# A change to a kernel

A Trainium2 kernel in raw Bass. Each change is traced through the code before it is run; then its result is given, and at the end why.

## The inputs

From the reference program:

~~~python
kernel_name = 'mk_rec_standalone_d1_rec_r8_4e9ec5'
~~~

The reference program's inputs, by name, type and shape:

~~~text
r_price: float32 [2048, 1]
r_user_id: int32 [2048, 1]
r_item_id: int32 [2048, 1]
r_age: int32 [2048, 1]
r_gender: int32 [2048, 1]
r_city: int32 [2048, 1]
r_category: int32 [2048, 1]
r_brand: int32 [2048, 1]
r_hour: int32 [2048, 1]
r_device: int32 [2048, 1]
L0_rec_emb_user: float32 [12500, 16]
L0_rec_emb_item: float32 [6250, 16]
L0_rec_emb_age: float32 [10, 8]
L0_rec_emb_gender: float32 [3, 4]
L0_rec_emb_city: float32 [100, 8]
L0_rec_emb_category: float32 [50, 8]
L0_rec_emb_brand: float32 [1000, 8]
L0_rec_emb_hour: float32 [24, 4]
L0_rec_emb_device: float32 [5, 4]
L0_rec_w_dense: float32 [19943]
L0_rec_b_dense: float32 []
L0_rec_fm_v: float32 [19943, 16]
L0_rec_W1: float32 [77, 256]
L0_rec_b1: float32 [256]
L0_rec_W2: float32 [256, 128]
L0_rec_b2: float32 [128]
L0_rec_W3: float32 [128, 64]
L0_rec_b3: float32 [64]
L0_rec_Wo: float32 [64, 1]
L0_rec_bo: float32 [1]
~~~

## The kernel

This version passes the check below. Parts that the changes do not touch are left out, as marked.

~~~python
import numpy as np
import concourse.bass as bass
from concourse import mybir
from contextlib import ExitStack
P = 128
BATCH = 2048
TILES = BATCH // P
NAMES = ["user", "item", "age", "gender", "city", "category", "brand", "hour", "device"]
VOCABS = [12500, 6250, 10, 3, 100, 50, 1000, 24, 5]
DIMS = [16, 16, 8, 4, 8, 8, 8, 4, 4]
E = 16
NFEAT = len(NAMES)
NF = sum(VOCABS) + 1
OFFSET = [sum(VOCABS[:i]) for i in range(NFEAT)]
REC = 2 * E + 1
BRAND = NAMES.index("brand")
SMALL = [f for f in range(2, NFEAT) if f != BRAND]
TINY = [NAMES.index("age"), NAMES.index("gender"), NAMES.index("device")]
TINY_ROWS = max(VOCABS[f] for f in TINY)
SLOT_FEATS = TINY + [f for f in SMALL if f not in TINY] + [BRAND]
SMALL_EMB = sum(DIMS[f] for f in SMALL)
SMALL_COLS = SMALL_EMB + E + 1
CHUNK_A = {NAMES.index("city"): 0, NAMES.index("hour"): VOCABS[NAMES.index("city")]}
TINY_AT = VOCABS[NAMES.index("category")]
CHUNK_B = {NAMES.index("category"): 0} | {f: TINY_AT + i * TINY_ROWS for i, f in enumerate(TINY)}
ROWS_A = sum(VOCABS[f] for f in CHUNK_A)
ROWS_B = TINY_AT + len(TINY) * TINY_ROWS
BRAND_DIM = DIMS[BRAND]
BRAND_COLS = BRAND_DIM + E + 1
BLOCK = 8
BLOCK_SHIFT = 3
TAB_COLS = 2 * SMALL_COLS + BLOCK * BRAND_COLS
MACH = E + 1
COL_DEEP = MACH
COL_ITEM = REC
COL_ITEM_MACH = COL_ITEM + E
# ... lines 37 to 40 left out
DEEP = COL_BRAND_MACH - COL_DEEP
Z_COLS = COL_BRAND_MACH + MACH
H1, H2, H3 = 256, 128, 64
PAIR = 2
# ... lines 45 to 52 stand in the diff
C_SLOTV = C_IOTA + BLOCK
C_SLOTV1 = C_SLOTV + 1
C_CMP = C_SLOTV1 + 1
C_COLS = C_CMP + 3
PB1 = C_COLS
PB2, PB3, PWO = PB1 + 2, PB1 + 3, PB1 + 4
# ... lines 59 to 68 stand in the diff
    NS = len(SLOT_FEATS)
    with ExitStack() as ctx:
        def sb(name, shape, dt=fp32):
            return ctx.enter_context(nc.sbuf_tensor(name, shape, dt))
        def ps(name, shape):
# ... lines 74 to 82 stand in the diff
        w_sb = sb("w_sb", [P, W_COLS])
        w1s = w_sb[0:DEEP, 0:H1]
        w2s = w_sb[:, H1:H1 + 2 * H2].rearrange("p (c n) -> p c n", c=2)
        w3s = w_sb[:, H1 + 2 * H2:W_COLS]
# ... lines 87 to 92 stand in the diff
        pos = sb("pos", [P, NFEAT, TILES])
        low_ok = sb("low_ok", [P, NFEAT, TILES])
        valid = sb("valid", [P, NFEAT, TILES])
        same = sb("same", [P, NFEAT - 1, NFEAT - 1, TILES])
        dup = sb("dup", [P, NFEAT - 1, TILES])
        kept = sb("kept", [P, TILES, 2])
        bneg = sb("bneg", [P, TILES])
        bsum = sb("bsum", [P, TILES])
        bclip = sb("bclip", [P, TILES], i32)
        blow = sb("blow", [P, TILES], i32)
        bmask = sb("bmask", [P, TILES, BLOCK])
        below = sb("below", [P, NFEAT - 2, TILES])
        above = sb("above", [P, NFEAT - 2, TILES])
# ... lines 106 to 117 stand in the diff
        rest = [sb(f"rest{k}", [P, TAB_COLS]) for k in range(2)]
        prs = sb("prs", [P, TILES])
        prsq = sb("prsq", [P, TILES])
        prq = sb("prq", [P, TILES])
# ... lines 122 to 125 left out
        Z = sb("Z", [P, TILES, Z_COLS])
        XT = sb("XT", [DEEP, BATCH])
        h1 = sb("h1", [P, 2, BATCH])
        h2 = sb("h2", [P, BATCH])
        h3 = sb("h3", [2 * H3, GROUPS, P])
        bprod = sb("bprod", [P, 2, PAIR, BLOCK, BRAND_COLS])
# ... lines 132 to 135 left out
        S = sb("S", [P, TILES, E + 1])
# ... lines 137 to 141 left out
        gidx = sb("gidx", [P, NFEAT], i32)
# ... lines 143 to 147 left out
        gsumsq = sb("gsumsq", [P, E])
        gs = sb("gs", [P, 1])
        psF = [ps(f"psF{i}", [P, 512]) for i in range(2)]
        psX = ps("psX", [P, 512])
# ... lines 152 to 159 stand in the diff
            return slice(STARTS[g] * P, (STARTS[g] + SIZES[g]) * P)
        def brand_ps(g):
            return psF[g % 2][:, 0:SIZES[g] * BLOCK * BRAND_COLS]
# ... lines 163 to 187 stand in the diff
        front_done = sem("front_done")
        brand_ready = sem("brand_ready")
        front_read = sem("front_read")
        small_read = sem("small_read")
# ... lines 192 to 201 left out
        gidx_ready = sem("gidx_ready")
        grow_in = sem("grow_in")
        pool_turn = sem("pool_turn")
        gdve_done = sem("gdve_done")
# ... lines 206 to 228 stand in the diff
        @block.gpsimd
        def _(pool):
            nc.gpsimd.memset(ident[:, :], 0.0).then_inc(ident0, 1)
            nc.gpsimd.memset(ones[:, :], 1.0).then_inc(ones_ready, 1)
            pool.wait_ge(ident0, 1)
            nc.gpsimd.affine_select(out=ident[:, :], in_=ident[:, :], compare_op=ALU.not_equal, fill=1.0, base=0,
                                    pattern=[[-1, P]], channel_multiplier=1).then_inc(ident_ready, 1)
# ... lines 236 to 246 stand in the diff
            with pool.If(outside_found > 0):
                with pool.Fori(0, TILES) as t:
                    pool.wait_ge(gidx_ready, t + 1)
                    pool.sem_inc(pool_turn, 1)
                    for f in range(NFEAT):
                        pool.indirect_dma_start(
                            out=grow[:, f, :], out_offset=None, in_=user_rec,
                            in_offset=bass.IndirectOffsetOnAxis(ap=gidx[:, f:f + 1], axis=0),
                        ).then_inc(grow_in, 16)
# ... lines 256 to 273 stand in the diff
                               small_ps(g)[:, :, 0:SMALL_EMB]).then_inc(small_read, 1)
            def xt_copy(g):
                act.wait_ge(xt_done, g + 1)
                nc.scalar.copy(XT[:, tokens(g)], psX[0:DEEP, 0:SIZES[g] * P]).then_inc(xt_ready, 1)
            def h1_relu(g, c):
                act.wait_ge(h1_done, 2 * g + c + 1)
                nc.scalar.activation(h1[:, c, tokens(g)], psH1[c][:, 0:SIZES[g] * P], ACT.Relu,
                                     bias=par[:, PB1 + c:PB1 + c + 1]).then_inc((h1a_ready, h1b_ready)[c], 1)
            def h2_relu(g):
                act.wait_ge(h2_done, g + 1)
                nc.scalar.activation(h2[:, tokens(g)], psH2[:, 0:SIZES[g] * P], ACT.Relu,
                                     bias=par[:, PB2:PB2 + 1]).then_inc(h2_ready, 1)
            def h3_relu(g):
                act.wait_ge(h3_done, g + 1)
                n = SIZES[g] * H3
                nc.scalar.activation(h3[0:n, g, :], psH3[0:n, 0:P], ACT.Relu,
                                     bias=par[0:n, PB3:PB3 + 1]).then_inc(h3_ready, 1)
            small_embeddings(0)
            for g in range(GROUPS + 1):
                if g < GROUPS:
# ... lines 294 to 296 left out
                if g + 1 < GROUPS:
                    small_embeddings(g + 1)
                if g < GROUPS:
                    h1_relu(g, 0)
                    if g < GROUPS - 1:
# ... lines 302 to 305 left out
        def _(dve):
            done = [0]
            def mark(ins):
                ins.then_inc(dve_done, 1)
                done[0] += 1
                return done[0]
            def bt(ap, n):
                return ap.unsqueeze(2).to_broadcast([ap.shape[0], ap.shape[1], n])
# ... lines 314 to 341 stand in the diff
            sv = small_tab[:, :, SMALL_EMB:SMALL_EMB + E]
            bv = brand_tab[:, :, BRAND_DIM:BRAND_DIM + E]
            mark(nc.vector.tensor_tensor(tsq[:, 0:2, :], sv, sv, ALU.mult))
            m = mark(nc.vector.tensor_tensor(tsq[:, 2:2 + BLOCK, :], bv, bv, ALU.mult))
            dve.wait_ge(dve_done, m)
            m = mark(nc.vector.reduce_sum(tsum[:, :], tsq[:, :, :], AX))
            dve.wait_ge(dve_done, m)
            sl = small_tab[:, :, SMALL_COLS - 1]
            bl = brand_tab[:, :, BRAND_COLS - 1]
            mark(nc.vector.scalar_tensor_tensor(out=sl, in0=tsum[:, 0:2], scalar=-0.5, in1=sl,
# ... lines 352 to 376 stand in the diff
                m = mark(nc.vector.tensor_tensor(above[:, :, :], small_ids, bt(cst[:, C_VOC + 2:C_VOC + NFEAT], TILES),
                                                 ALU.is_ge))
                dve.wait_ge(dve_done, m)
                mark(nc.vector.tensor_tensor(pos[:, :, :], pq[:, :, :], wrap[:, :, :], ALU.add))
                m = mark(nc.vector.tensor_tensor(outside[:, :, :], below[:, :, :], above[:, :, :], ALU.max))
                dve.wait_ge(dve_done, m)
                nc.vector.reduce_max(anyout[:, :], outside[:, :, :].rearrange("p f t -> p (f t)"), AX)\
                    .then_inc(anyout_ready, 1)
                mark(nc.vector.tensor_scalar(low_ok[:, :, :], pos[:, :, :], 0.0, None, ALU.is_ge))
                def compare(f):
                    n = NFEAT - 1 - f
                    return mark(nc.vector.tensor_tensor(same[:, f, 0:n, :], pos[:, f + 1:NFEAT, :],
                                                        pos[:, f:f + 1, :].to_broadcast([P, n, TILES]), ALU.is_equal))
                return compare(0), compare(1)
            def weights_of_rows(m):
# ... lines 392 to 394 left out
                def weight(f):
                    return mark(nc.vector.scalar_tensor_tensor(out=kept[:, :, f], in0=dup[:, f, :], scalar=0.0,
                                                               in1=valid[:, f, :], op0=ALU.is_equal, op1=ALU.mult))
                dve.wait_ge(dve_done, m)
                mark(nc.vector.scalar_tensor_tensor(out=valid[:, :, :], in0=pos[:, :, :], scalar=float(NF - 2),
                                                    in1=low_ok[:, :, :], op0=ALU.is_le, op1=ALU.mult))
                duplicated(0)
                m = duplicated(1)
                dve.wait_ge(dve_done, m)
                weight(0)
                return weight(1)
            def price_terms():
                vl = lastb[:, 0:E]
                mark(nc.vector.tensor_scalar(prs[:, :], pr[:, :], 0.001, None, ALU.mult))
                mark(nc.vector.tensor_tensor(vlsq[:, :], vl, vl, ALU.mult))
                m = mark(nc.vector.tensor_tensor(bsc[:, :], lastb[:, E + 1:E + 2], lastb[:, E + 2:E + 3], ALU.add))
                dve.wait_ge(dve_done, m)
                mark(nc.vector.tensor_tensor(base[:, :, :], bt(prs[:, :], E + 1),
                                             lastb[:, 0:E + 1].unsqueeze(1).to_broadcast([P, TILES, E + 1]), ALU.mult))
                mark(nc.vector.tensor_tensor(prsq[:, :], prs[:, :], prs[:, :], ALU.mult))
                m = mark(nc.vector.reduce_sum(vlq[:, :], vlsq[:, :], AX))
                dve.wait_ge(dve_done, m)
                m = mark(nc.vector.tensor_scalar(prq[:, :], prsq[:, :], vlq[:, 0:1], -0.5, ALU.mult, ALU.mult))
# ... lines 418 to 434 stand in the diff
                dve.wait_ge(front_done, g + 1)
                prod = bprod[:, g % 2, 0:SIZES[g]]
                mark(nc.vector.tensor_tensor(
# ... lines 438 to 443 stand in the diff
                for t in range(SIZES[g]):
                    nc.vector.reduce_sum(Z[:, STARTS[g] + t, COL_BRAND:Z_COLS],
                                         prod[:, t].rearrange("p j c -> p c j"), AX).then_inc(brand_ready, 1)
            def h1b(g):
                dve.wait_ge(h1_done, 2 * g + 2)
                nc.vector.tensor_scalar(h1[:, 1, tokens(g)], psH1[1][:, 0:SIZES[g] * P], par[:, PB1 + 1:PB1 + 2],
                                        0.0, ALU.add, ALU.max).then_inc(h1b_ready, 1)
            def machine(groups):
                ts = slice(STARTS[groups[0]], STARTS[groups[-1]] + SIZES[groups[-1]])
                for g in groups:
                    dve.wait_ge(rows_in[g], SIZES[g] * 2 * 16)
                w = wrows[:, ts].rearrange("p t f c -> p (t f) c")
                pair = Z[:, ts, 0:2 * COL_ITEM_MACH].rearrange("p t (f c) -> p t f c", f=2)[:, :, :, 0:MACH]
                m = mark(nc.vector.tensor_tensor(
                    wrows[:, ts], pair, kept[:, ts, :].unsqueeze(3).to_broadcast([P, ts.stop - ts.start, 2, MACH]), ALU.mult))
                dve.wait_ge(dve_done, m)
                mark(nc.vector.tensor_tensor(rsq[:, ts].rearrange("p t f c -> p (t f) c"), w[:, :, 0:E], w[:, :, 0:E],
                                             ALU.mult))
                m = mark(nc.vector.tensor_tensor(S[:, ts, :], wrows[:, ts, 0, :], wrows[:, ts, 1, :], ALU.add))
                dve.wait_ge(dve_done, m)
                mark(nc.vector.reduce_sum(rq[:, ts], rsq[:, ts].rearrange("p t f c -> p t (f c)"), AX))
                m = mark(nc.vector.tensor_tensor(S[:, ts, :], S[:, ts, :], front[:, ts, :], ALU.add))
                dve.wait_ge(dve_done, m)
                m = mark(nc.vector.tensor_tensor(S[:, ts, :], S[:, ts, :], Z[:, ts, COL_BRAND_MACH:Z_COLS], ALU.add))
                dve.wait_ge(dve_done, m)
                m = mark(nc.vector.tensor_tensor(ssq[:, ts, :], S[:, ts, 0:E], S[:, ts, 0:E], ALU.mult))
                dve.wait_ge(dve_done, m)
                m = mark(nc.vector.reduce_sum(sq[:, ts], ssq[:, ts, :], AX))
                dve.wait_ge(dve_done, m)
                m = mark(nc.vector.tensor_tensor(sq[:, ts], sq[:, ts], rq[:, ts], ALU.subtract))
# ... lines 474 to 484 stand in the diff
            dve.wait_ge(dve_done, m)
# ... lines 486 to 497 stand in the diff
                if g in MACHINE_AFTER:
                    m = machine(MACHINE_AFTER[g])
            dve.wait_ge(dve_done, m)
            with dve.If(outside_found > 0):
# ... lines 502 to 506 left out
                for f in range(NFEAT - 1):
                    n = NFEAT - 1 - f
                    link(nc.vector.tensor_tensor(same[:, f, 0:n, :], pos[:, f + 1:NFEAT, :],
                                                 pos[:, f:f + 1, :].to_broadcast([P, n, TILES]), ALU.is_equal))
                    link(nc.vector.reduce_max(dup[:, f, :], same[:, f, 0:n, :].rearrange("p g t -> p t g"), AX))
                    link(nc.vector.scalar_tensor_tensor(out=gkept[:, :, f], in0=dup[:, f, :], scalar=0.0,
                                                        in1=valid[:, f, :], op0=ALU.is_equal, op1=ALU.mult))
                link(nc.vector.tensor_copy(gkept[:, :, NFEAT - 1], valid[:, NFEAT - 1, :]))
                before, steps = step[0], 10
                with dve.Fori(0, TILES) as t:
                    at = [before]
                    def chain(ins):
# ... lines 519 to 525 stand in the diff
                        gw[:, :, :], grow[:, :, 0:E + 1],
                        gkept[:, bass.ds(t, 1), :].rearrange("p a f -> p (a f)").unsqueeze(2)
                        .to_broadcast([P, NFEAT, E + 1]), ALU.mult))
                    chain(nc.vector.tensor_tensor(gsq[:, :, :], gw[:, :, 0:E], gw[:, :, 0:E], ALU.mult))
                    chain(nc.vector.reduce_sum(gq[:, :], gsq[:, :, :].rearrange("p f c -> p (f c)"), AX))
                    chain(nc.vector.reduce_sum(gsum[:, 0, :], gw[:, :, :].rearrange("p f c -> p c f"), AX))
                    chain(nc.vector.tensor_tensor(gsum[:, :, :], gsum[:, :, :], base[:, bass.ds(t, 1), :], ALU.add))
                    chain(nc.vector.tensor_tensor(gsumsq[:, :], gsum[:, 0, 0:E], gsum[:, 0, 0:E], ALU.mult))
                    chain(nc.vector.reduce_sum(gs[:, :], gsumsq[:, :], AX))
                    chain(nc.vector.tensor_tensor(gs[:, :], gs[:, :], gq[:, :], ALU.subtract))
                    chain(nc.vector.scalar_tensor_tensor(out=fm[:, bass.ds(t, 1)], in0=gs[:, :], scalar=0.5,
                                                         in1=gsum[:, 0, E:E + 1], op0=ALU.mult, op1=ALU.add))
                    assert at[0] - before == steps
            dve.wait_ge(deep_done, GROUPS)
# ... lines 540 to 566 stand in the diff
            def transposes(g):
                pe.wait_ge(brand_ready, STARTS[g] + SIZES[g])
                pe.wait_ge(small_read, g + 1)
                pe.wait_ge(rows_in[g], SIZES[g] * 2 * 16)
                if g >= 1:
                    pe.wait_ge(xt_ready, g)
                for t in range(SIZES[g]):
                    last = nc.tensor.transpose(psX[0:DEEP, t * P:(t + 1) * P],
                                               Z[:, STARTS[g] + t, COL_DEEP:COL_BRAND_MACH], ident[:, :])
                last.then_inc(xt_done, 1)
            def layer1(g):
# ... lines 578 to 581 left out
                for c in range(2):
                    nc.tensor.matmul(psH1[c][:, 0:SIZES[g] * P], w1s[:, c * P:(c + 1) * P], XT[:, tokens(g)],
                                     start=True, stop=True).then_inc(h1_done, 1)
            def layer2(g):
                if g >= 1:
                    pe.wait_ge(h2_ready, g)
                n = SIZES[g] * P
                pe.wait_ge(h1a_ready, g + 1)
                nc.tensor.matmul(psH2[:, 0:n], w2s[:, 0, :], h1[:, 0, tokens(g)], start=True, stop=False)
                pe.wait_ge(h1b_ready, g + 1)
                nc.tensor.matmul(psH2[:, 0:n], w2s[:, 1, :], h1[:, 1, tokens(g)], start=False, stop=True)\
                    .then_inc(h2_done, 1)
            def layer3(g):
# ... lines 595 to 597 left out
                for i in range(SIZES[g]):
                    t = STARTS[g] + i
                    last = nc.tensor.matmul(psH3[i * H3:(i + 1) * H3, 0:P], w3s[:, :], h2[:, t * P:(t + 1) * P],
# ... lines 601 to 613 stand in the diff
            pe.wait_ge(w_in, 16)
            pe.wait_ge(facts_in, 16)
# ... lines 616 to 622 stand in the diff
                if g >= 2 and g != GROUPS - 1:
# ... lines 624 to 657 stand in the diff
    c[:, C_CMP + 2] = np.arange(P)
    return c
def lay_out(inputs):
    x = {k: np.asarray(v) for k, v in inputs.items()}
    ids = np.stack([x[f"r_{n}_id"] if f"r_{n}_id" in x else x[f"r_{n}"] for n in NAMES])[:, :, 0]
    by_tile = ids.reshape(NFEAT, P, TILES)
# ... lines 664 to 673 stand in the diff
    for k, feats in enumerate((CHUNK_A, CHUNK_B)):
        c0 = k * SMALL_COLS
        for f, at in feats.items():
            rows = slice(at, at + VOCABS[f])
            here = slice(OFFSET[f], OFFSET[f] + VOCABS[f])
            tables[rows, c0 + emb_at[f]:c0 + emb_at[f] + DIMS[f]] = emb[f]
            tables[rows, c0 + SMALL_EMB:c0 + SMALL_EMB + E] = fm_v[here]
            tables[rows, c0 + SMALL_COLS - 1:c0 + SMALL_COLS] = w_dense[here]
    here = slice(OFFSET[BRAND], OFFSET[BRAND] + VOCABS[BRAND])
    brand = np.concatenate([emb[BRAND], fm_v[here], w_dense[here]], 1)
    tables[0:VOCABS[BRAND] // BLOCK, 2 * SMALL_COLS:] = brand.reshape(VOCABS[BRAND] // BLOCK, BLOCK * BRAND_COLS)
    w1_at = [sum(DIMS[:f]) for f in range(NFEAT + 1)]
    order = [0, 1] + SMALL + [NFEAT] + [BRAND]
    w1 = [x["L0_rec_W1"][w1_at[f]:w1_at[f] + (DIMS + [1])[f]] for f in order]
    w1 = np.concatenate(w1[:2] + [np.zeros((MACH, H1), np.float32)] + w1[2:])
    weights = np.zeros((P, W_COLS), np.float32)
    weights[0:DEEP, 0:H1] = w1
    weights[:, H1:H1 + 2 * H2] = x["L0_rec_W2"].reshape(2, P, H2).transpose(1, 0, 2).reshape(P, -1)
    weights[:, H1 + 2 * H2:] = x["L0_rec_W3"]
    facts = np.zeros((P, FACTS), np.float32)
    facts[:, 0:C_COLS] = constants()
    facts[:, PB1:PB1 + 2] = x["L0_rec_b1"].reshape(2, P).T
    facts[:, PB2] = x["L0_rec_b2"]
    for i in range(2):
        facts[i * H3:(i + 1) * H3, PB3] = x["L0_rec_b3"]
# ... lines 699 to 708 stand in the diff
        "item_rec": records(1, ("embedding", "machine")),
        "tables": tables,
        "weights": weights,
# ... lines 712 to 720 left out
~~~

## The check

Each version is built for the chip and then run in the instruction-level simulator with its race detector on. The run must end, and the outputs must be finite and agree with the reference within bounds. A version can fail by a data race, a semaphore race, a deadlock, NaN or inf, wrong values, a read of memory that it has not written, or a refusal by the build. The simulator fills memory that was never written with NaN and refuses most reads of bytes that still belong to an earlier tile.

## Change 1, to the kernel above

~~~diff
--- before.py
+++ after.py
@@ -45,8 +45,10 @@
 SIZES = [PAIR] * (TILES // PAIR - 1) + [1] * PAIR
 STARTS = [sum(SIZES[:g]) for g in range(len(SIZES))]
 GROUPS = len(SIZES)
+FLAG_GROUP = 4
 MACHINE_AFTER = {1: (0, 1), 3: (2, 3), 5: (4, 5), 7: (6,), 8: (7, 8)}
-HOT_AT = [0, 2, 6, 10, TILES]
+QUADS = 4
+QUAD = P // QUADS
 C_OFF = 0
 C_VOC = C_OFF + NFEAT
 C_IOTA = C_VOC + NFEAT
@@ -59,10 +61,15 @@
 P_PRICE = PWO + 2
 P_LAST = P_PRICE + TILES
 FACTS = P_LAST + E + 3
-INTS = NFEAT * TILES + P
+S_SHIFT = PAIR * P
+S_COLS = S_SHIFT + 1
+CHUNKS = 3
+SPARE = 4
 W_COLS = H1 + 2 * H2 + H3
-def rec_kernel(nc, ints, facts, user_rec, item_rec, tables, weights, scratch, out):
-    fp32, bf16, i32, u8 = mybir.dt.float32, mybir.dt.bfloat16, mybir.dt.int32, mybir.dt.uint8
+ID_SHIFT = NF + OFFSET[1]
+RECS = 2 * NF + OFFSET[1]
+def rec_kernel(nc, row_ids, slots, spread, ints, facts, user_rec, item_rec, tables, weights, out):
+    fp32, bf16, fp16, i32 = mybir.dt.float32, mybir.dt.bfloat16, mybir.dt.float16, mybir.dt.int32
     ALU = mybir.AluOpType
     ACT = mybir.ActivationFunctionType
     AX = mybir.AxisListType.X
@@ -74,9 +81,11 @@
             return ctx.enter_context(nc.psum_tensor(name, shape, fp32))
         def sem(name):
             return ctx.enter_context(nc.semaphore(name))
-        ints_sb = sb("ints_sb", [P, INTS], i32)
-        ids = ints_sb[:, 0:NFEAT * TILES].rearrange("p (f t) -> p f t", f=NFEAT)
-        slot_ids = ints_sb[0:NS * TILES, NFEAT * TILES:INTS]
+        rid_sb = sb("rid_sb", [P, 2, TILES], i32)
+        slot_sb = sb("slot_sb", [P, S_COLS], i32)
+        slot_ids = slot_sb[:, 0:S_SHIFT]
+        emap = sb("emap", [P, PAIR, CHUNKS, P], fp16)
+        ids = sb("ids", [P, NFEAT, TILES], i32)
         cst = par = sb("facts_sb", [P, FACTS])
         pr = cst[:, P_PRICE:P_LAST]
         lastb = cst[:, P_LAST:FACTS]
@@ -87,6 +96,8 @@
         tab = sb("tab", [P, TAB_COLS])
         ident = sb("ident", [P, P])
         ones = sb("ones", [P, 1])
+        rq2 = sb("rq2", [P, 2, TILES])
+        ridx = sb("ridx", [P, 2, TILES], i32)
         pq = sb("pq", [P, NFEAT, TILES])
         idx = sb("idx", [P, NFEAT, TILES], i32)
         wrap = sb("wrap", [P, NFEAT, TILES])
@@ -106,12 +117,12 @@
         outside = sb("outside", [P, NFEAT - 2, TILES])
         anyout = sb("anyout", [P, 1])
         flag = sb("flag", [1, 1], i32)
-        sneg = sb("sneg", [NS * TILES, P])
-        ssum = sb("ssum", [NS * TILES, P])
-        sclip = sb("sclip", [NS * TILES, P], i32)
-        s8 = sb("s8", [NS * TILES, P], u8)
-        idrow = [sb(f"idrow{c}", [P, BATCH], u8) for c in range(3)]
-        hot = [sb(f"hot{c}", [P, BATCH], bf16) for c in range(3)]
+        sneg = sb("sneg", [P, PAIR * P])
+        ssum = sb("ssum", [P, PAIR * P])
+        sclip = sb("sclip", [P, PAIR * P], i32)
+        shigh = sb("shigh", [P, PAIR * P], i32)
+        s16 = sb("s16", [P, PAIR * P], fp16)
+        hot = sb("hot", [P, TILES, CHUNKS, P], bf16)
         tsq = sb("tsq", [P, 2 + BLOCK, E])
         tsum = sb("tsum", [P, 2 + BLOCK])
         part = [sb(f"part{k}", [P, TAB_COLS], bf16) for k in range(3)]
@@ -152,8 +163,12 @@
         psH1 = [ps(f"psH1{c}", [P, 512]) for c in range(2)]
         psH2 = ps("psH2", [P, 512])
         psH3 = ps("psH3", [P, 512])
-        psY = ps("psY", [P, 512])
-        psFlag = psY[0:1, 511:512]
+        psY = psH3[:, P:P + TILES]
+        psFlag = psF[FLAG_GROUP % 2][0:1, 511:512]
+        psId = ps("psId", [P, 512])
+        def ids_ps(t):
+            bank = (psId, psH1[0], psH1[1], psH2)[t] if t < SPARE else psId
+            return bank[:, 0:CHUNKS * P].rearrange("p (c n) -> p c n", c=CHUNKS)
         def tiles(g):
             return slice(STARTS[g], STARTS[g] + SIZES[g])
         def tokens(g):
@@ -163,25 +178,26 @@
         def small_ps(g):
             o = PAIR * BLOCK * BRAND_COLS
             return psF[g % 2][:, o:o + SIZES[g] * SMALL_COLS].rearrange("p (t c) -> p t c", t=SIZES[g])
+        rid_in = sem("rid_in")
+        slot_in = sem("slot_in")
+        emap_in = sem("emap_in")
         ints_in = sem("ints_in")
         facts_in = sem("facts_in")
         tab_in = sem("tab_in")
         w_in = sem("w_in")
         dve_done = sem("dve_done")
         idx_ready = sem("idx_ready")
-        s8_ready = sem("s8_ready")
-        scratch_ready = sem("scratch_ready")
-        idrow_in = [sem(f"idrow_in{c}") for c in range(3)]
+        shigh_ready = sem("shigh_ready")
+        s16_ready = sem("s16_ready")
+        spread_done = sem("spread_done")
         hot_ready = sem("hot_ready")
         tab_summed = sem("tab_summed")
         part_ready = sem("part_ready")
         rest_ready = sem("rest_ready")
-        tab_ready = sem("tab_ready")
         ident0 = sem("ident0")
         ident_ready = sem("ident_ready")
         ones_ready = sem("ones_ready")
         anyout_ready = sem("anyout_ready")
-        flag_sum = sem("flag_sum")
         flag_ready = sem("flag_ready")
         zprice_ready = sem("zprice_ready")
         rows_in = [sem(f"rows_in{g}") for g in range(GROUPS)]
@@ -206,23 +222,12 @@
         y_ready = sem("y_ready")
         out_done = sem("out_done")
         block = ctx.enter_context(nc.Block())
-        def spread(eng, chunk, at, n, f):
-            s = SLOT_FEATS.index(f)
-            eng.dma_start(idrow[chunk][at:at + n, :], scratch[s:s + 1, :].to_broadcast([n, BATCH]))\
-               .then_inc(idrow_in[chunk], 16)
         @block.sync
         def _(sp):
-            sp.dma_start(ints_sb[:, :], ints).then_inc(ints_in, 16)
-            sp.dma_start(tab[:, :], tables).then_inc(tab_in, 16)
-            sp.wait_ge(s8_ready, 1)
-            sp.dma_start(scratch.rearrange("f (t p) -> (f t) p", p=P), s8[:, :]).then_inc(scratch_ready, 16)
-            sp.wait_ge(scratch_ready, 16)
-            spread(sp, 2, 0, P, BRAND)
-            category = NAMES.index("category")
-            spread(sp, 1, 0, VOCABS[category], category)
-            sp.dma_start(idrow[1][TINY_AT:ROWS_B, :],
-                         scratch[0:len(TINY), :].unsqueeze(1).to_broadcast([len(TINY), TINY_ROWS, BATCH]))\
-              .then_inc(idrow_in[1], 16)
+            sp.dma_start(rid_sb[:, :, :], row_ids).then_inc(rid_in, 16)
+            sp.dma_start(slot_sb[:, :], slots).then_inc(slot_in, 16)
+            sp.dma_start(emap[:, :, :, :], spread).then_inc(emap_in, 16)
+            sp.dma_start(ids[:, :, :], ints).then_inc(ints_in, 16)
             sp.wait_ge(y_ready, 1)
             sp.dma_start(out.rearrange("(p t) -> p t", t=TILES), y[:, :]).then_inc(out_done, 16)
             sp.wait_ge(out_done, 16)
@@ -236,11 +241,11 @@
             for g in range(GROUPS):
                 for t in range(STARTS[g], STARTS[g] + SIZES[g]):
                     for f, table, at in ((0, user_rec, 0), (1, item_rec, COL_ITEM)):
-                        if t == 0:
-                            pool.wait_ge(idx_ready, f + 1)
+                        if t == 0 and f == 0:
+                            pool.wait_ge(idx_ready, 1)
                         pool.indirect_dma_start(
                             out=Z[:, t, at:at + REC], out_offset=None, in_=table,
-                            in_offset=bass.IndirectOffsetOnAxis(ap=idx[:, f, t:t + 1], axis=0),
+                            in_offset=bass.IndirectOffsetOnAxis(ap=ridx[:, f, t:t + 1], axis=0),
                         ).then_inc(rows_in[g], 16)
             pool.wait_ge(flag_ready, 1)
             outside_found = pool.value_load(flag[0:1, 0:1])
@@ -256,18 +261,18 @@
         @block.scalar
         def _(act):
             act.dma_start(cst[:, :], facts).then_inc(facts_in, 16)
+            act.dma_start(tab[:, :], tables).then_inc(tab_in, 16)
             act.dma_start(w_sb[:, :], weights).then_inc(w_in, 16)
             act.wait_ge(facts_in, 16)
             nc.scalar.copy(Z[:, :, COL_PRICE], pr[:, :]).then_inc(zprice_ready, 1)
+            act.wait_ge(shigh_ready, 1)
+            nc.scalar.copy(s16[:, :], shigh[:, :]).then_inc(s16_ready, 1)
             act.wait_ge(tab_summed, 1)
             nc.scalar.copy(part[0][:, :], tab[:, :]).then_inc(part_ready, 1)
-            act.wait_ge(scratch_ready, 16)
-            for f, at in CHUNK_A.items():
-                spread(act, 0, at, VOCABS[f], f)
             act.wait_ge(rest_ready, 1)
             nc.scalar.copy(part[1][:, :], rest[0][:, :]).then_inc(part_ready, 1)
             act.wait_ge(rest_ready, 2)
-            nc.scalar.copy(part[2][:, :], rest[1][:, :]).then_inc(tab_ready, 1)
+            nc.scalar.copy(part[2][:, :], rest[1][:, :]).then_inc(part_ready, 1)
             def small_embeddings(g):
                 act.wait_ge(front_read, g + 1)
                 nc.scalar.copy(Z[:, tiles(g), COL_SMALL:COL_PRICE],
@@ -314,28 +319,23 @@
             def remainder(k, src):
                 dve.wait_ge(part_ready, k + 1)
                 nc.vector.tensor_tensor(rest[k][:, :], src[:, :], part[k][:, :], ALU.subtract).then_inc(rest_ready, 1)
-            dve.wait_ge(ints_in, 16)
-            for f in range(2):
-                m = mark(nc.vector.tensor_scalar(pq[:, f, :], ids[:, f, :], float(OFFSET[f] + NF), 0.0, ALU.add, ALU.max))
-            for f in range(2):
-                dve.wait_ge(dve_done, m - 1 + f)
-                nc.vector.tensor_scalar(idx[:, f, :], pq[:, f, :], float(2 * NF - 1), None, ALU.min)\
-                    .then_inc(idx_ready, 1)
-            nslot = NS * TILES
+            dve.wait_ge(rid_in, 16)
+            m = mark(nc.vector.tensor_scalar(rq2[:, :, :], rid_sb[:, :, :], float(ID_SHIFT), 0.0, ALU.add, ALU.max))
+            dve.wait_ge(dve_done, m)
+            nc.vector.tensor_scalar(ridx[:, :, :], rq2[:, :, :], float(RECS - 1), None, ALU.min).then_inc(idx_ready, 1)
+            dve.wait_ge(slot_in, 16)
             dve.wait_ge(facts_in, 16)
-            m = mark(nc.vector.tensor_scalar(sneg[:, :], slot_ids[:, :], 0.0, cst[0:nslot, C_SLOTV:C_SLOTV + 1],
+            m = mark(nc.vector.tensor_scalar(sneg[:, :], slot_ids, 0.0, cst[:, C_SLOTV:C_SLOTV + 1],
                                              ALU.is_lt, ALU.mult))
             dve.wait_ge(dve_done, m)
-            m = mark(nc.vector.tensor_tensor(ssum[:, :], sneg[:, :], slot_ids[:, :], ALU.add))
+            m = mark(nc.vector.tensor_tensor(ssum[:, :], sneg[:, :], slot_ids, ALU.add))
             dve.wait_ge(dve_done, m)
-            m = mark(nc.vector.tensor_scalar(sclip[:, :], ssum[:, :], 0.0, cst[0:nslot, C_SLOTV1:C_SLOTV1 + 1],
+            m = mark(nc.vector.tensor_scalar(sclip[:, :], ssum[:, :], 0.0, cst[:, C_SLOTV1:C_SLOTV1 + 1],
                                              ALU.max, ALU.min))
             dve.wait_ge(dve_done, m)
-            b0 = (NS - 1) * TILES
-            m = mark(nc.vector.tensor_scalar(sclip[b0:nslot, :], sclip[b0:nslot, :], BLOCK_SHIFT, None,
-                                             ALU.arith_shift_right))
-            dve.wait_ge(dve_done, m)
-            nc.vector.tensor_copy(s8[:, :], sclip[:, :]).then_inc(s8_ready, 1)
+            nc.vector.tensor_tensor(shigh[:, :], sclip[:, :],
+                                    slot_sb[:, S_SHIFT:S_COLS].to_broadcast([P, PAIR * P]),
+                                    ALU.arith_shift_right).then_inc(shigh_ready, 1)
             dve.wait_ge(tab_in, 16)
             small_tab = tab[:, 0:2 * SMALL_COLS].rearrange("p (a c) -> p a c", a=2)
             brand_tab = tab[:, 2 * SMALL_COLS:TAB_COLS].rearrange("p (a c) -> p a c", a=BLOCK)
@@ -352,25 +352,24 @@
                                                 op0=ALU.mult, op1=ALU.add))
             nc.vector.scalar_tensor_tensor(out=bl, in0=tsum[:, 2:2 + BLOCK], scalar=-0.5, in1=bl,
                                            op0=ALU.mult, op1=ALU.add).then_inc(tab_summed, 1)
-            bid = ids[:, BRAND, :]
-            m = mark(nc.vector.tensor_scalar(bneg[:, :], bid, 0.0, float(VOCABS[BRAND]), ALU.is_lt, ALU.mult))
-            dve.wait_ge(dve_done, m)
-            m = mark(nc.vector.tensor_tensor(bsum[:, :], bneg[:, :], bid, ALU.add))
-            dve.wait_ge(dve_done, m)
-            m = mark(nc.vector.tensor_scalar(bclip[:, :], bsum[:, :], 0.0, float(VOCABS[BRAND] - 1), ALU.max, ALU.min))
-            dve.wait_ge(dve_done, m)
-            m = mark(nc.vector.tensor_scalar(blow[:, :], bclip[:, :], BLOCK - 1, None, ALU.bitwise_and))
-            dve.wait_ge(dve_done, m)
-            remainder(0, tab)
-            mask_m = mark(nc.vector.tensor_tensor(
-                bmask[:, :, :], bt(blow[:, :], BLOCK),
-                cst[:, C_IOTA:C_IOTA + BLOCK].unsqueeze(1).to_broadcast([P, TILES, BLOCK]), ALU.is_equal))
-            remainder(1, rest[0])
+            def brand_masks():
+                dve.wait_ge(ints_in, 16)
+                bid = ids[:, BRAND, :]
+                m = mark(nc.vector.tensor_scalar(bneg[:, :], bid, 0.0, float(VOCABS[BRAND]), ALU.is_lt, ALU.mult))
+                dve.wait_ge(dve_done, m)
+                m = mark(nc.vector.tensor_tensor(bsum[:, :], bneg[:, :], bid, ALU.add))
+                dve.wait_ge(dve_done, m)
+                m = mark(nc.vector.tensor_scalar(bclip[:, :], bsum[:, :], 0.0, float(VOCABS[BRAND] - 1), ALU.max, ALU.min))
+                dve.wait_ge(dve_done, m)
+                m = mark(nc.vector.tensor_scalar(blow[:, :], bclip[:, :], BLOCK - 1, None, ALU.bitwise_and))
+                dve.wait_ge(dve_done, m)
+                return mark(nc.vector.tensor_tensor(
+                    bmask[:, :, :], bt(blow[:, :], BLOCK),
+                    cst[:, C_IOTA:C_IOTA + BLOCK].unsqueeze(1).to_broadcast([P, TILES, BLOCK]), ALU.is_equal))
             def weights_of_features():
-                m = mark(nc.vector.tensor_tensor(pq[:, :, :], ids, bt(cst[:, C_OFF:C_OFF + NFEAT], TILES), ALU.add))
-                dve.wait_ge(dve_done, m)
-                nc.vector.tensor_scalar(idx[:, 2:NFEAT, :], pq[:, 2:NFEAT, :], 0.0, float(2 * NF - 1),
-                                        ALU.max, ALU.min).then_inc(idx_ready, 1)
+                m = mark(nc.vector.tensor_tensor(pq[:, :, :], ids[:, :, :], bt(cst[:, C_OFF:C_OFF + NFEAT], TILES), ALU.add))
+                dve.wait_ge(dve_done, m)
+                mark(nc.vector.tensor_scalar(idx[:, :, :], pq[:, :, :], 0.0, float(2 * NF - 1), ALU.max, ALU.min))
                 mark(nc.vector.tensor_scalar(wrap[:, :, :], pq[:, :, :], float(NF), float(-NF), ALU.is_ge, ALU.mult))
                 small_ids = ids[:, 2:NFEAT, :]
                 mark(nc.vector.tensor_scalar(below[:, :, :], small_ids, 0.0, None, ALU.is_lt))
@@ -418,17 +417,12 @@
                 dve.wait_ge(dve_done, m)
                 return mark(nc.vector.scalar_tensor_tensor(out=base[:, :, E], in0=prq[:, :], scalar=bsc[:, 0:1],
                                                              in1=base[:, :, E], op0=ALU.add, op1=ALU.add))
-            def one_hot(b):
-                cols = slice(HOT_AT[b] * P, HOT_AT[b + 1] * P)
-                for c, n, loads in ((2, P, 1), (0, ROWS_A, 2), (1, ROWS_B, 2)):
-                    if b == 0:
-                        dve.wait_ge(idrow_in[c], 16 * loads)
-                    nc.vector.tensor_tensor(hot[c][0:n, cols], idrow[c][0:n, cols],
-                                            cst[0:n, C_CMP + c:C_CMP + c + 1]
-                                            .to_broadcast([n, cols.stop - cols.start]), ALU.is_equal)\
-                        .then_inc(hot_ready, 1)
+            def one_hot(t):
+                dve.wait_ge(spread_done, t + 1)
+                nc.vector.tensor_tensor(hot[:, t], ids_ps(t),
+                                        cst[:, C_CMP:C_CMP + CHUNKS].unsqueeze(2).to_broadcast([P, CHUNKS, P]),
+                                        ALU.is_equal).then_inc(hot_ready, 1)
             def flag_copy():
-                dve.wait_ge(flag_sum, 1)
                 nc.vector.tensor_copy(flag[:, :], psFlag).then_inc(flag_ready, 1)
             def brand_block(g):
                 ts = tiles(g)
@@ -438,6 +432,8 @@
                     prod.rearrange("p t j c -> p (t j) c"), brand_ps(g).rearrange("p (a c) -> p a c", c=BRAND_COLS),
                     bt(bmask[:, ts, :].rearrange("p t j -> p (t j)"), BRAND_COLS), ALU.mult))
                 m = done[0]
+                if g == FLAG_GROUP:
+                    flag_copy()
                 nc.vector.tensor_tensor(front[:, ts, :], small_ps(g)[:, :, SMALL_EMB:SMALL_COLS], base[:, ts, :],
                                         ALU.add).then_inc(front_read, 1)
                 dve.wait_ge(dve_done, m)
@@ -474,11 +470,17 @@
                 dve.wait_ge(dve_done, m)
                 return mark(nc.vector.scalar_tensor_tensor(out=fm[:, ts], in0=sq[:, ts], scalar=0.5,
                                                            in1=S[:, ts, E], op0=ALU.mult, op1=ALU.add))
-            m = price_terms()
+            remainder(0, tab)
             one_hot(0)
             one_hot(1)
-            dve.wait_ge(dve_done, m)
+            remainder(1, rest[0])
+            one_hot(2)
+            one_hot(3)
+            mask_m = brand_masks()
+            m = price_terms()
+            dve.wait_ge(dve_done, max(m, mask_m))
             brand_block(0)
+            one_hot(4)
             brand_block(1)
             _, compared = weights_of_features()
             m = weights_of_rows(compared)
@@ -486,12 +488,12 @@
             for g in range(GROUPS):
                 if g == GROUPS - 1:
                     h1b(g)
-                if g == 0:
-                    flag_copy()
+                if 2 * g + 5 < TILES:
+                    one_hot(2 * g + 5)
                 if g + 2 < GROUPS:
                     brand_block(g + 2)
-                if g < 2:
-                    one_hot(g + 2)
+                if 2 * g + 6 < TILES:
+                    one_hot(2 * g + 6)
                 if g == GROUPS - 1:
                     dve.wait_ge(flag_ready, 1)
                     outside_found = dve.value_load(flag[0:1, 0:1])
@@ -519,7 +521,8 @@
                         at[0] += 1
                         ins.then_inc(gdve_done, 1)
                         dve.wait_ge(gdve_done, t * steps + at[0])
-                    chain(nc.vector.tensor_copy(gidx[:, :], idx[:, :, bass.ds(t, 1)].rearrange("p f a -> p (f a)")))
+                    chain(nc.vector.tensor_scalar(gidx[:, :], idx[:, :, bass.ds(t, 1)].rearrange("p f a -> p (f a)"),
+                                                  float(ID_SHIFT - NF), None, ALU.add))
                     dve.sem_inc(gidx_ready, 1)
                     dve.wait_ge(grow_in, (t + 1) * (NFEAT * 16))
                     chain(nc.vector.tensor_tensor(
@@ -540,27 +543,36 @@
             nc.vector.tensor_tensor(y[:, :], psY[:, 0:TILES], fm[:, :], ALU.add).then_inc(y_ready, 1)
         @block.tensor
         def _(pe):
+            def spread_ids(t):
+                q, h, i = t // (PAIR * PAIR), t // PAIR % PAIR, t % PAIR
+                rows = slice(q * QUAD, q * QUAD + PAIR * NS)
+                if t >= SPARE:
+                    pe.wait_ge(hot_ready, t)
+                for c in range(CHUNKS):
+                    last = nc.tensor.matmul(ids_ps(t)[:, c, :], emap[rows, h, c, :], s16[rows, i * P:(i + 1) * P],
+                                            start=True, stop=True)
+                last.then_inc(spread_done, 1)
             def lookups(g):
-                if g == 0:
-                    pe.wait_ge(tab_ready, 1)
                 if g >= 2:
                     pe.wait_ge(small_read, g - 1)
-                before = 3 * sum(a <= STARTS[g] for a in HOT_AT[1:])
-                pe.wait_ge(hot_ready, before + 1)
+                if g == FLAG_GROUP:
+                    pe.wait_ge(ones_ready, 1)
+                    pe.wait_ge(anyout_ready, 1)
+                    nc.tensor.matmul(psFlag, anyout[:, :], ones[:, :], start=True, stop=True)
+                pe.wait_ge(hot_ready, STARTS[g] + SIZES[g])
                 width = BLOCK * BRAND_COLS
-                def token_tile(t):
-                    return slice((STARTS[g] + t) * P, (STARTS[g] + t + 1) * P)
                 for t in range(SIZES[g]):
                     for k in range(3):
-                        nc.tensor.matmul(brand_ps(g)[:, t * width:(t + 1) * width], hot[2][:, token_tile(t)],
+                        if g == 0 and t == 0:
+                            pe.wait_ge(part_ready, k + 1)
+                        nc.tensor.matmul(brand_ps(g)[:, t * width:(t + 1) * width], hot[:, STARTS[g] + t, 2, :],
                                          part[k][:, 2 * SMALL_COLS:TAB_COLS], start=(k == 0), stop=(k == 2))
-                pe.wait_ge(hot_ready, before + 3)
                 for t in range(SIZES[g]):
                     for k in range(3):
-                        nc.tensor.matmul(small_ps(g)[:, t, :], hot[0][0:ROWS_A, token_tile(t)],
+                        nc.tensor.matmul(small_ps(g)[:, t, :], hot[0:ROWS_A, STARTS[g] + t, 0, :],
                                          part[k][0:ROWS_A, 0:SMALL_COLS], start=(k == 0), stop=False)
                     for k in range(3):
-                        last = nc.tensor.matmul(small_ps(g)[:, t, :], hot[1][0:ROWS_B, token_tile(t)],
+                        last = nc.tensor.matmul(small_ps(g)[:, t, :], hot[0:ROWS_B, STARTS[g] + t, 1, :],
                                                 part[k][0:ROWS_B, SMALL_COLS:2 * SMALL_COLS],
                                                 start=False, stop=(k == 2))
                 last.then_inc(front_done, 1)
@@ -601,13 +613,16 @@
                                             start=True, stop=True)
                 last.then_inc(h3_done, 1)
             def layer4(g):
-                if g == 0:
-                    pe.wait_ge(flag_ready, 1)
                 pe.wait_ge(h3_ready, g + 1)
                 n = SIZES[g]
                 nc.tensor.matmul(psY[:, tiles(g)], h3[0:n * H3, g, :], par[0:n * H3, PWO:PWO + n],
                                  start=True, stop=True).then_inc(deep_done, 1)
+            pe.wait_ge(emap_in, 16)
+            pe.wait_ge(s16_ready, 1)
+            for t in range(SPARE):
+                spread_ids(t)
             lookups(0)
+            spread_ids(4)
             lookups(1)
             pe.wait_ge(ident_ready, 1)
             pe.wait_ge(zprice_ready, 1)
@@ -616,7 +631,10 @@
             for g in range(GROUPS + 2):
                 if g < GROUPS:
                     transposes(g)
+                if 2 * g + 5 < TILES:
+                    spread_ids(2 * g + 5)
                 if g == 0:
+                    spread_ids(6)
                     lookups(2)
                 if 1 <= g <= GROUPS:
                     layer2(g - 1)
@@ -624,34 +642,44 @@
                     layer4(g - 2)
                 if g < GROUPS:
                     layer1(g)
-                if g == 0:
-                    pe.wait_ge(ones_ready, 1)
-                    pe.wait_ge(anyout_ready, 1)
-                    nc.tensor.matmul(psFlag, anyout[:, :], ones[:, :], start=True, stop=True).then_inc(flag_sum, 1)
+                if g == GROUPS - 1:
+                    layer4(g - 2)
                 if 1 <= g <= GROUPS:
                     layer3(g - 1)
-                if g == GROUPS - 1:
-                    layer4(g - 2)
                 if 1 <= g < GROUPS - 2:
+                    if 2 * g + 6 < TILES:
+                        spread_ids(2 * g + 6)
                     lookups(g + 2)
 def build(nc, arrays):
     args = {name: nc.dram_tensor(name, a.shape, mybir.dt.from_np(a.dtype), kind="ExternalInput").ap()
             for name, a in arrays.items()}
-    scratch = nc.dram_tensor("slot_rows", (len(SLOT_FEATS), BATCH), mybir.dt.uint8, kind="Internal").ap()
     out = nc.dram_tensor("out", (BATCH,), mybir.dt.float32, kind="ExternalOutput").ap()
-    rec_kernel(nc, scratch=scratch, out=out, **args)
+    rec_kernel(nc, out=out, **args)
 def edge(table, before, after):
     return np.concatenate([np.repeat(table[:1], before, 0), table, np.repeat(table[-1:], after, 0)])
+def slot_rows():
+    n = len(SLOT_FEATS)
+    return [(q, h, s, q * QUAD + h * n + s) for q in range(QUADS) for h in range(PAIR) for s in range(n)]
+def spread_map():
+    m = np.zeros((P, PAIR, CHUNKS, P), np.float16)
+    for q, h, s, row in slot_rows():
+        f = SLOT_FEATS[s]
+        for k, feats in enumerate((CHUNK_A, CHUNK_B)):
+            if f in feats:
+                m[row, h, k, feats[f]:feats[f] + (TINY_ROWS if f in TINY else VOCABS[f])] = 1
+        if f == BRAND:
+            m[row, h, 2, :] = 1
+    return m
 def constants():
     c = np.zeros((P, C_COLS), np.float32)
     for f in range(NFEAT):
         c[:, C_OFF + f] = OFFSET[f] + NF
         c[:, C_VOC + f] = VOCABS[f]
     c[:, C_IOTA:C_IOTA + BLOCK] = np.arange(BLOCK)
-    for s, f in enumerate(SLOT_FEATS):
-        c[s * TILES:(s + 1) * TILES, C_SLOTV] = VOCABS[f]
-        c[s * TILES:(s + 1) * TILES, C_SLOTV1] = VOCABS[f] - 1
-    c[0:ROWS_B, C_CMP + 1] = -1
+    for q, h, s, row in slot_rows():
+        c[row, C_SLOTV] = VOCABS[SLOT_FEATS[s]]
+        c[row, C_SLOTV1] = VOCABS[SLOT_FEATS[s]] - 1
+    c[:, C_CMP:C_CMP + 2] = -1
     for k, feats in enumerate((CHUNK_A, CHUNK_B)):
         for f, at in feats.items():
             c[at:at + VOCABS[f], C_CMP + k] = np.arange(VOCABS[f])
@@ -664,10 +692,11 @@
     emb = [x[f"L0_rec_emb_{n}"] for n in NAMES]
     fm_v, w_dense = x["L0_rec_fm_v"], x["L0_rec_w_dense"][:, None]
     def records(f, order):
-        v, o = VOCABS[f], OFFSET[f]
-        rows = np.concatenate([edge(emb[f], NF + o - v, 0), edge(emb[f], 0, NF - o - v)])
+        v, before = VOCABS[f], ID_SHIFT - NF - OFFSET[f]
+        rows = np.concatenate([edge(emb[f], ID_SHIFT - v, 0), edge(emb[f], 0, RECS - ID_SHIFT - v)])
         machine = np.concatenate([fm_v, w_dense], 1)
-        parts = {"machine": np.concatenate([machine, machine]), "embedding": rows}
+        machine = edge(np.concatenate([machine, machine]), before, OFFSET[1] - before)
+        parts = {"machine": machine, "embedding": rows}
         return np.concatenate([parts[name] for name in order], 1)
     tables = np.zeros((P, TAB_COLS), np.float32)
     emb_at = {f: sum(DIMS[g] for g in SMALL[:i]) for i, f in enumerate(SMALL)}
@@ -699,10 +728,16 @@
         facts[i * H3:(i + 1) * H3, PWO + i] = x["L0_rec_Wo"][:, 0]
     facts[:, P_PRICE:P_LAST] = x["r_price"].reshape(P, TILES)
     facts[:, P_LAST:] = np.concatenate([fm_v[-1], w_dense[-1], x["L0_rec_b_dense"].reshape(1), x["L0_rec_bo"]])
-    ints = np.zeros((P, INTS), np.int32)
-    ints[:, 0:NFEAT * TILES] = by_tile.transpose(1, 0, 2).reshape(P, -1)
-    ints[0:len(SLOT_FEATS) * TILES, NFEAT * TILES:] = by_tile[SLOT_FEATS].transpose(0, 2, 1).reshape(-1, P)
+    ints = np.ascontiguousarray(by_tile.transpose(1, 0, 2), dtype=np.int32)
+    slots = np.zeros((P, S_COLS), np.int32)
+    for q, h, s, row in slot_rows():
+        first = (q * PAIR + h) * PAIR
+        slots[row, 0:S_SHIFT] = by_tile[SLOT_FEATS[s], :, first:first + PAIR].T.reshape(-1)
+        slots[row, S_SHIFT] = BLOCK_SHIFT if SLOT_FEATS[s] == BRAND else 0
     return {
+        "row_ids": np.ascontiguousarray(ints[:, 0:2]),
+        "slots": slots,
+        "spread": spread_map(),
         "ints": ints,
         "facts": facts,
         "user_rec": records(0, ("machine", "embedding")),
~~~

### Trace

1. Hunks in order.
- Constants: HOT_AT goes; FLAG_GROUP=4, QUADS=4, QUAD=32, S_COLS=257, CHUNKS=3, SPARE=4, ID_SHIFT, RECS arrive.
- SBUF: `ints_sb`, `idrow`, `s8` go; `rid_sb`, `slot_sb`, `emap`, `ids`, `rq2`, `ridx`, `shigh`, `s16` arrive; `hot` becomes [P,16,3,P].
- PSUM: `psY` moves to psH3 columns 128-143, `psFlag` to psF[0] column 511; `psId` is new; ids_ps(0..3) uses psId, psH1[0], psH1[1], psH2.
- Semaphores: `rid_in`, `slot_in`, `emap_in`, `shigh_ready`, `s16_ready`, `spread_done` added; `flag_sum`, `tab_ready`, `scratch_ready`, `idrow_in`, `s8_ready` removed.
- SP, Pool, ACT: new loads, `ridx` gathers, the `s16` copy; part[2] increments `part_ready`.
- DVE: one record index, slot chain, deferred brand masks, 16 one_hots, flag_copy inside brand_block(4), shifted `gidx`.
- PE: spread_ids, flag matmul in lookups(4), layer4(6) ahead of layer3(7).
- Host: spread map, constants, wider record tables, slots.

2. Sizes. TILES=16; SIZES are seven 2s and two 1s, so GROUPS=9 and STARTS=0,2,...,12,14,15. NS=7, so each quad uses 14 rows from 0, 32, 64 or 96. NF=19943, OFFSET[1]=12500, ID_SHIFT=32443, RECS=52386. PSUM tensors are psF×2, psX, psH1×2, psH2, psH3, psId: eight banks, with psId replacing psY. SBUF: `hot` stays 12288 bytes per partition and three 2048-byte `idrow` rows go, against a few KiB added.

3. Do the gathers fetch the same rows? The index is clamp(id+32443, 0, 52385). For users `before`=12500, so machine row r is old row r-12500, edge-clamped at 0; for items `before`=0 with 12500 rows appended. Embedding halves are 32443 and 19943 rows, with emb[0] at 32443 and wrapped negatives just below. Both parts total 52386. In the fallback, `gidx` is idx+12500, which lands on machine[idx] in `user_rec`. `idx` now has all nine features, written with mark and covered by later waits. Pool waits `idx_ready` 1 once, and a single op writes all of `ridx`.

4. Slot chain. `slot_in` and `facts_in` precede it. Unused rows hold id 0, bound 0 and shift 0, so `s16` is finite everywhere. Is the new shift legal? Both inputs and the output are int32 in SBUF from partition 0, and the shift is 0 or 3. The Trainium skill gives integer shifts raw-bit handling; it shows no ban on a tensor shift amount. ACT converts values at most 124 to fp16, which is exact. `shigh_ready` and `s16_ready` order that copy.

5. Spread matmuls. For t=6: q=1, h=1, i=0, rows 32..45. `emap[rows,1,c,:]` is nonzero only for h=1 rows, each output row naming at most one slot. The slot row was loaded from tiles first=(2+1)*2=6 and 7, so i=0 is tile 6. At t=15: q=3, h=1, i=1, rows 96..109, first=14. The skill permits row starts 0/32/64/96. lhsT [14,128] and rhs [14,128] give [128,128] fp32; three chunks fill 384 of 512 columns. Comparison cells for unused rows are -1 against 0. Tiny features span 10 mapped rows, and cells beyond their vocabulary are -1.

6. Different row tiles of one tiling mode into one bank and quadrant collide on PE if nothing orders them; can t=7 (q=1) and t=8 (q=2) meet in psId? spread_ids(8) waits `hot_ready` 8, hence one_hot(7), which waited `spread_done` 8. Closed. Borrowed banks: lookups(1) waits `hot_ready` 4 before layer1(0) writes psH1 or layer2(0) writes psH2, so one_hots 1, 2 and 3 have read them.

7. Startup cycle? ACT needs shigh, then tab_summed; DVE reaches remainder(0) after part[0]. PE issues spreads 0..3 needing only `emap_in` and `s16_ready`. one_hots 0 and 1 run; remainder(1) waits `part_ready` 2, which ACT supplies after `rest_ready` 1. PE lookups(0) waits hot 2 and part 1,2,3; the third follows remainder(1). one_hots 2 and 3 bring hot to 4; spread 4 waits 4. brand_block(0) waits `front_done` 1, and one_hot(4) gets `spread_done` 5. lookups(1) and brand_block(1) follow.

8. Loop. PE g=0: transposes(0), spread 5 (hot 5), spread 6 (hot 6), lookups(2) (hot 6). DVE g=0: one_hot(5) makes 6, brand_block(2), one_hot(6) makes 7. PE g=1: spread 7 (hot 7), later spread 8 (hot 8); DVE has one_hot(7) first. At g=4: spread 13 waits 13, supplied by DVE g=3; spread 14 waits 14, supplied by one_hot(13). At g=5: spread 15 waits 15, from one_hot(14); lookups(7) waits 15. At g=6 lookups(8) waits 16. Each t in 4..15 is issued once. No wait points to later work.

9. Does the removed `flag_sum` expose the flag? PE runs the flag matmul in lookups(4) after `anyout_ready`, which DVE gave before its loop. Matmuls complete in program order, so front_done=5 covers it, and flag_copy follows brand_block(4)'s wait. psF[0]'s previous reads were released: small_read 3 covers ACT and front, and transposes(2) waited for brand_ready, which follows the product's own `dve_done` wait. Lookup columns end at 400+106=506, below 511. Later start=True matmuls clear bits, not data, as already holds for neighbouring results.

10. Can lookups(6) hit psF[0] during flag_copy? It waits small_read 5, hence front_read 5, raised by the DVE op after flag_copy. VectorE's queue is strict FIFO. Is a later increment credited for earlier completion? The tab_summed handoff does this as well: ACT reads `sl`, whose producer only marks dve_done, after an increment on the following `bl` op. The flag bytes are also disjoint from the lookup bytes. The collision would need flag_copy to outlast front's completion, which FIFO order excludes. Pool and DVE both wait flag_ready before value_load.

11. Sharing psH3. layer3 writes columns 0..127, layer4 columns 128..143. layer4(g) waits h3_ready g+1, so h3_relu(g) has left the bank, and layer3(g+1) is issued after layer4(g). At g=8 the swap gives layer4(6), then layer3(7); at g=9 layer4(7), layer3(8); at g=10 layer4(8). h3_relu(6) needs layer3(6), issued at g=7. No accumulation is open across these. K=64 in layer4(7) overlaps rows with K=128, so the row tiles are not disjoint. The final psY read waits deep_done 9. The left-out ACT lines place h3_relu; nothing printed makes it need layer3(7).

12. Remaining reads. `bmask` and `base` are covered by max(m, mask_m). brand_masks waits ints_in before `ids`, so weights_of_features is covered too. `hot` slices 0:124 and 0:80 match the part rows. part waits at group 0 cover k=0..2 before the small lookups.

13. Weighing. No definite fault emerged. The riskiest access is the flag's bank sharing, closed by front_done 5 before flag_copy and by front_read 5 behind small_read 5 afterwards. The psId reuse is closed by `pe.wait_ge(hot_ready, t)`. Residual doubt sits on the tensor-tensor arithmetic shift and the 14-row operand at partition 96. The forecast is that it passes.

Verdict before the run: it passes the check (chance of passing: 83 in 100).

### Result

The version passed the check. It also gave the right result on a Trainium2 chip.

## Why change 1 passed

A near version failed with a data race:

~~~text
PsumBankConflict: PSUM bank conflict (core 0): PE WRITE(psX) and the earlier DVE READ(psX) both use PSUM bank 2, partitions 0-31, and nothing orders them: the earlier instruction is DVE instruction #37 and engine PE is only synchronized with DVE instructions through #36.
Prior Instruction I-393 : DVE TensorTensor wait:S[spread_done]>=3 out=[dt.bfloat16@hot2_set+512:[[2048, 128], [1, 256]]] in=[dt.float32@psX_set+256:[[512, 128], [1, 256]], dt.float32@facts_sb_set+30:[[72, 128], [0, 256]]] op=AluOpType.is_equal  update:S[hot_ready]++1
[cut]
~~~

From that version to this one (the hunks that bear on the fault; 13 others are left out):

~~~diff
--- before.py
+++ after.py
@@ -164,7 +164,10 @@
         psH2 = ps("psH2", [P, 512])
         psH3 = ps("psH3", [P, 512])
-        psY = ps("psY", [P, 512])
-        psFlag = psY[0:1, 511:512]
-        psId = [psH2[:, PAIR * P:2 * PAIR * P], psH3[:, PAIR * P:2 * PAIR * P], psX[:, PAIR * P:2 * PAIR * P]]
+        psY = psH3[:, P:P + TILES]
+        psFlag = psF[FLAG_GROUP % 2][0:1, 511:512]
+        psId = ps("psId", [P, 512])
+        def ids_ps(t):
+            bank = (psId, psH1[0], psH1[1], psH2)[t] if t < SPARE else psId
+            return bank[:, 0:CHUNKS * P].rearrange("p (c n) -> p c n", c=CHUNKS)
         def tiles(g):
             return slice(STARTS[g], STARTS[g] + SIZES[g])
@@ -416,14 +418,10 @@
                 return mark(nc.vector.scalar_tensor_tensor(out=base[:, :, E], in0=prq[:, :], scalar=bsc[:, 0:1],
                                                              in1=base[:, :, E], op0=ALU.add, op1=ALU.add))
-            def one_hot(b):
-                cols = slice(b * PAIR * P, (b + 1) * PAIR * P)
-                dve.wait_ge(spread_done, b + 1)
-                for c, n in ((2, P), (0, ROWS_A), (1, ROWS_B)):
-                    nc.vector.tensor_tensor(hot[c][0:n, cols], psId[c][0:n, :],
-                                            cst[0:n, C_CMP + c:C_CMP + c + 1]
-                                            .to_broadcast([n, cols.stop - cols.start]), ALU.is_equal)\
-                        .then_inc(hot_ready, 1)
+            def one_hot(t):
+                dve.wait_ge(spread_done, t + 1)
+                nc.vector.tensor_tensor(hot[:, t], ids_ps(t),
+                                        cst[:, C_CMP:C_CMP + CHUNKS].unsqueeze(2).to_broadcast([P, CHUNKS, P]),
+                                        ALU.is_equal).then_inc(hot_ready, 1)
             def flag_copy():
-                dve.wait_ge(flag_sum, 1)
                 nc.vector.tensor_copy(flag[:, :], psFlag).then_inc(flag_ready, 1)
             def brand_block(g):
@@ -473,11 +473,13 @@
             remainder(0, tab)
             one_hot(0)
+            one_hot(1)
             remainder(1, rest[0])
-            one_hot(1)
+            one_hot(2)
+            one_hot(3)
             mask_m = brand_masks()
             m = price_terms()
             dve.wait_ge(dve_done, max(m, mask_m))
             brand_block(0)
-            one_hot(2)
+            one_hot(4)
             brand_block(1)
             _, compared = weights_of_features()
@@ -542,11 +544,11 @@
         @block.tensor
         def _(pe):
-            def spread_ids(b):
-                q, h = b // PAIR, b % PAIR
+            def spread_ids(t):
+                q, h, i = t // (PAIR * PAIR), t // PAIR % PAIR, t % PAIR
                 rows = slice(q * QUAD, q * QUAD + PAIR * NS)
-                if b >= 1:
-                    pe.wait_ge(hot_ready, 3 * b)
-                for c, n in ((2, P), (0, ROWS_A), (1, ROWS_B)):
-                    last = nc.tensor.matmul(psId[c][0:n, :], emap[rows, h, E_CHUNK[c]:E_CHUNK[c] + n], s16[rows, :],
+                if t >= SPARE:
+                    pe.wait_ge(hot_ready, t)
+                for c in range(CHUNKS):
+                    last = nc.tensor.matmul(ids_ps(t)[:, c, :], emap[rows, h, c, :], s16[rows, i * P:(i + 1) * P],
                                             start=True, stop=True)
                 last.then_inc(spread_done, 1)
@@ -554,22 +556,22 @@
                 if g >= 2:
                     pe.wait_ge(small_read, g - 1)
-                pair = STARTS[g] // PAIR
-                pe.wait_ge(hot_ready, 3 * pair + 1)
+                if g == FLAG_GROUP:
+                    pe.wait_ge(ones_ready, 1)
+                    pe.wait_ge(anyout_ready, 1)
+                    nc.tensor.matmul(psFlag, anyout[:, :], ones[:, :], start=True, stop=True)
+                pe.wait_ge(hot_ready, STARTS[g] + SIZES[g])
                 width = BLOCK * BRAND_COLS
-                def token_tile(t):
-                    return slice((STARTS[g] + t) * P, (STARTS[g] + t + 1) * P)
                 for t in range(SIZES[g]):
                     for k in range(3):
                         if g == 0 and t == 0:
                             pe.wait_ge(part_ready, k + 1)
-                        nc.tensor.matmul(brand_ps(g)[:, t * width:(t + 1) * width], hot[2][:, token_tile(t)],
+                        nc.tensor.matmul(brand_ps(g)[:, t * width:(t + 1) * width], hot[:, STARTS[g] + t, 2, :],
                                          part[k][:, 2 * SMALL_COLS:TAB_COLS], start=(k == 0), stop=(k == 2))
-                pe.wait_ge(hot_ready, 3 * pair + 3)
                 for t in range(SIZES[g]):
                     for k in range(3):
-                        nc.tensor.matmul(small_ps(g)[:, t, :], hot[0][0:ROWS_A, token_tile(t)],
+                        nc.tensor.matmul(small_ps(g)[:, t, :], hot[0:ROWS_A, STARTS[g] + t, 0, :],
                                          part[k][0:ROWS_A, 0:SMALL_COLS], start=(k == 0), stop=False)
                     for k in range(3):
-                        last = nc.tensor.matmul(small_ps(g)[:, t, :], hot[1][0:ROWS_B, token_tile(t)],
+                        last = nc.tensor.matmul(small_ps(g)[:, t, :], hot[0:ROWS_B, STARTS[g] + t, 1, :],
                                                 part[k][0:ROWS_B, SMALL_COLS:2 * SMALL_COLS],
                                                 start=False, stop=(k == 2))
@@ -620,8 +620,8 @@
             pe.wait_ge(emap_in, 16)
             pe.wait_ge(s16_ready, 1)
-            spread_ids(0)
-            spread_ids(1)
+            for t in range(SPARE):
+                spread_ids(t)
             lookups(0)
-            spread_ids(2)
+            spread_ids(4)
             lookups(1)
             pe.wait_ge(ident_ready, 1)
~~~

The riskiest choice is where the spread ids sit in PSUM. The skill's PSUM page sets the rule: two engines must not be in one bank and quadrant together, even at disjoint columns.

The near version put ids in `psX[:, PAIR * P:2 * PAIR * P]`, beside the transposes. Its message names a DVE read waiting `spread_done` 3 and writing `hot2` at +512, which is chunk 2 of `one_hot(2)`. The PE write is likely `transposes(0)`. Before it, PE had waited for `hot_ready` 6 and `brand_ready` 2. Both come from DVE work ahead of `one_hot(2)`, whose first op raises `hot_ready` to 7, so PE knew DVE only through #36.

Here `ids_ps` never names `psX`. For t>=4 it uses `psId`, a bank that no other matmul writes. There `pe.wait_ge(hot_ready, t)` holds each rewrite until the previous tile's compare is done. Tiles 1 to 3 borrow psH1 and psH2, and `lookups(1)` waits for `hot_ready` 4 before `layer1(0)` or `layer2(0)` writes them.

The eighth bank is free because `psY` moved into psH3, where `h3_ready` and the order layer4(g), layer3(g+1) separate the uses. The flag moved to psF[0], covered by `front_done` 5.

The trace in hindsight. Step 6 decided it: it closes both the psId rewrites and the borrowed banks, and steps 9 to 11 close the flag and psH3 sharing. The trace never states that ids no longer share psX, the place where the near version failed. Step 11 partly rested on left-out ACT lines for the place of `h3_relu`. The result settles its two open doubts: the tensor-tensor arithmetic shift builds and gives right values, and so does the 14-row operand at partition 96, in the simulator and on the chip.

To carry over. When temporary PSUM results are placed in the spare columns of a bank, check that each of the other engine's later writes to any column of that bank and quadrant either waits for the last reader of the temporary or is itself waited for by its readers, since disjoint columns give no protection.
